# A change to a kernel

A Trainium2 kernel in Tile for eight cores. Each change is traced through the code before it is run; then its result is given, and at the end why.

## The inputs

From the reference program:

~~~python
kernel_name = 'mk_conv_preact_d1_conv_nchw256_efd0a5'
_drawn_inputs = setup_float32
def setup_float32(seed: int = 0):
    np.random.seed(seed)
    _w = jnp.asarray
    def _rec_inputs():
        import jax
        import jax.numpy as jnp
        _gk = jax.random.key(0)
        x = -0.0003957 + 1 * jax.random.normal(jax.random.fold_in(_gk, 1), (16, 256, 56, 56), jnp.float32)
        return x
    x = _rec_inputs()
    def _L0_conv_setup():
        import jax, jax.numpy as jnp
        import numpy as np
        OFFSETS8 = ((0, 1), (0, -1), (1, 0), (-1, 0), (1, 1), (1, -1), (-1, 1), (-1, -1))
        DIRS = 8
        key = jax.random.key(0)
        k1, k2, k3, k4 = jax.random.split(key, 4)
        B, C, H, W = (16, 256, 56, 56)
        x = jax.random.normal(k1, (B, C, H, W), dtype=jnp.float32)
        dw_weight = jax.random.normal(k2, (C, 1, 3, 3), dtype=jnp.float32) * 0.1
        pw_weight = jax.random.normal(k3, (DIRS * C, C), dtype=jnp.float32) * 0.05
        pw_bias = jax.random.normal(k4, (DIRS * C,), dtype=jnp.float32) * 0.01
        return {'x': x, 'dw_weight': dw_weight, 'pw_weight': pw_weight, 'pw_bias': pw_bias}
    _L0_conv_all = _L0_conv_setup()
    _L0_conv_in = {k: v for k, v in _L0_conv_all.items() if k in ('dw_weight', 'pw_weight', 'pw_bias', )}
    del _L0_conv_all
    return {
        "x": x,
        "L0_conv_dw_weight": _L0_conv_in["dw_weight"],
        "L0_conv_pw_weight": _L0_conv_in["pw_weight"],
        "L0_conv_pw_bias": _L0_conv_in["pw_bias"],
    }
def setup_float32(seed=0):
    import zlib
    import numpy as np
    out = dict(_drawn_inputs(seed))
    spreads = {}
    factors = {}
    for name, (base, spread) in spreads.items():
        noise = np.random.default_rng([zlib.crc32(name.encode()), seed]).standard_normal(out[name].shape)
        drawn = base * np.exp(spread * noise) if base else spread * noise
        out[name] = jnp.asarray(drawn.astype(out[name].dtype))
    for name, factor in factors.items():
        out[name] = (out[name] * factor).astype(out[name].dtype)
    return out
def setup_inputs():
    return {k: jnp.asarray(v).astype(jnp.bfloat16) for k, v in setup_float32(0).items()}
~~~

## The kernel

This version passes the check below.

~~~python
import contextlib
import ml_dtypes
import numpy as np
import concourse.bass as bass
import concourse.replica_groups as rg_lib
from concourse import mybir
from concourse.libnrt import ArmIdentity
BF = mybir.dt.bfloat16
F32 = mybir.dt.float32
ACT = mybir.ActivationFunctionType
ALU = mybir.AluOpType
ENG = mybir.EngineType
W = 56
CR = 14
CN = CR * W
BN = CN // 2
NPX = 2 * CN
DIRS = [[0, 4, 6], [1, 5, 7], [2], [3], [4], [5], [6], [7]]
SGN = [1.0, -1.0, 1.0, -1.0, 1.0, 1.0, -1.0, -1.0]
def input_shard_spec():
    return {"x": (("core_a", "core_b", "hbm"), None, None, None)}
def pair_view(v, stride):
    n = v.shape[1]
    w = v.unsqueeze(1).broadcast_to([128, 2, n])
    l = [list(t) for t in w.ap]
    l[1][0] = stride
    return bass.AP(v.tensor, v.offset, l)
def kernel(tc, ins, outs):
    nc = tc.nc
    x = ins["x"].rearrange("b c h w -> b c (h w)")
    dw = ins["L0_conv_dw_weight"].rearrange("c o kh kw -> c (o kh) kw")
    pw = ins["L0_conv_pw_weight"].rearrange("(i h p) c -> h p i c", h=2, p=128)
    pb = ins["L0_conv_pw_bias"].rearrange("(n p) -> n p", p=128)
    out = outs[0].rearrange("b c h w -> b c (h w)")
    arms = [ArmIdentity(k, n=128) for k in range(128)]
    pa_of = {a.logical: a.pa for a in arms}
    eye = np.eye(128, dtype=np.float32)
    grp = np.kron(np.eye(16, dtype=np.float32), np.full((8, 8), 0.125, np.float32))
    m32 = np.tile(np.eye(32, dtype=np.float32), (4, 1))
    msk = np.zeros((128, 1), np.float32)
    msk[105:114] = -1.0
    fold = np.zeros((128, 16), np.float32)
    for k in range(8):
        for i in DIRS[k]:
            for h in range(2):
                fold[2 * i + h, 8 * h + k] = SGN[k]
    const = np.concatenate([eye, -eye, grp, m32, msk, fold, np.zeros((128, 1), np.float32)], axis=1)
    const_d = nc.inline_tensor(const.astype(ml_dtypes.bfloat16))
    ind = np.zeros((32, 3, CR, W), np.float32)
    for t in range(3):
        for y in range(CR):
            rt = 0 if (t == 0 and y == 0) else 2 if (t == 2 and y == CR - 1) else 1
            for q in (0, 9):
                ind[q + 3 * rt, t, y, 0] = 1.0
                ind[q + 3 * rt + 1, t, y, 1 : W - 1] = 1.0
                ind[q + 3 * rt + 2, t, y, W - 1] = 1.0
    ind_d = nc.inline_tensor(ind.reshape(32, 3, CN).astype(ml_dtypes.bfloat16))
    units = [
        (0, 0, 0, 2), (0, 0, 2, 4), (0, 1, 0, 4), (0, 0, 4, 8), (0, 1, 4, 8),
        (1, 0, 0, 4), (1, 1, 0, 4), (1, 0, 4, 6), (1, 0, 6, 8), (1, 1, 4, 6), (1, 1, 6, 7), (1, 1, 7, 8),
    ]
    NU = len(units)
    SBU = {4: (0, 4), 6: (0, 4), 9: (0, 2), 10: (2, 3), 11: (3, 4)}
    FREE = {6: 5, 9: 8}
    with (
        tc.sbuf_pool(name="const", bufs=1) as cp,
        tc.sbuf_pool(name="work", bufs=2) as wp,
        tc.psum_pool(name="psum", bufs=4) as pp,
        contextlib.ExitStack() as stack,
    ):
        sbst = cp.tile([128, 7 * 4 * BN], BF, name="sbst")
        stages = []
        for k, (b, h, g0, g1) in enumerate(units):
            n = BN * (g1 - g0)
            if k in SBU:
                s0, s1 = SBU[k]
                stages.append(
                    sbst[:, 7 * BN * s0 : 7 * BN * s1].rearrange("p (s f) -> p s f", s=7)
                )
            else:
                stages.append(nc.dram_tensor("stage%d" % k, [7, 128, n], BF)[:].rearrange("s p f -> p s f"))
        cc = stack.enter_context(tc.collective(
            replica_groups=[list(range(8))],
            shared_outs=[sbst[:], *(stages[k] for k in range(NU) if k not in SBU)],
            sems=NU + len(FREE),
        ))
        stack.enter_context(
            tc.manual_schedule(engines={ENG.PE, ENG.Activation, ENG.DVE, ENG.Pool, ENG.SP})
        )
        def ps_tile():
            return pp.tile([128, 2, 512], F32, tag="ps", name="ps")
        cst = cp.tile([128, const.shape[1]], BF, name="cst")
        cf = cp.tile([128, 257], F32, name="cf")
        X = [cp.tile([128, 2, 58 * W], BF, name="X%d" % b) for b in range(2)]
        XC = [cp.tile([128, 8, CN], BF, name="XC%d" % t) for t in range(3)]
        dwc = cp.tile([96, 8, 3], BF, name="dwc")
        dws = cp.tile([128, 2, 9], BF, name="dws")
        braw = cp.tile([16, 128], BF, name="braw")
        Wt = cp.tile([128, 2, 2, 8, 128], BF, name="Wt")
        Wc = cp.tile([128, 8, 4, 32], BF, name="Wc")
        bs = cp.tile([128, 16], F32, name="bs")
        KT = cp.tile([128, 256], F32, name="KT")
        dk = cp.tile([128, 2, 32], F32, name="dk")
        da = cp.tile([128, 2, 3, 3], F32, name="da")
        warm = cp.tile([128, 1], F32, name="warm")
        mh = cp.tile([128, 2], F32, name="mh")
        IDF, GF, MSK = cf[:, 0:128], cf[:, 128:256], cf[96:128, 256:257]
        IDB = {1.0: cst[:, 0:128], -1.0: cst[:, 128:256]}
        M32 = cst[0:96, 384:416]
        FOLD = cst[0:16, 417:433]
        def load_xc(b, c, k0=0, k1=8):
            t = 0 if c == 0 else 2 if c == 3 else 1
            src = x[b].rearrange("(k c) f -> c k f", c=32)
            for d in range(3):
                lo = CR * c + d - 1
                clo, chi = max(lo, 0), min(lo + CR, W)
                nc.sync.dma_start(
                    out=XC[t][32 * d : 32 * d + 32, k0:k1, (clo - lo) * W : (chi - lo) * W],
                    in_=src[:, k0:k1, clo * W : chi * W],
                )
        def load_ind(t):
            nc.sync.dma_start(
                out=XC[t][96:128, :, :], in_=ind_d[:, t].unsqueeze(1).broadcast_to([32, 8, CN])
            )
        def m_tile():
            return wp.tile([128, 2 * NPX], BF, tag="m", name="m", bufs=7)
        wraw = {}
        def load_w(h):
            wraw[h] = m_tile()[:, 0:2048].rearrange("p (i c) -> p i c", c=256)
            nc.sync.dma_start(out=wraw[h], in_=pw[h])
        def load_xc_sb(b, c):
            t = 0 if c == 0 else 2 if c == 3 else 1
            for d in range(3):
                lo = CR * c + d - 1
                clo, chi = max(lo, 0), min(lo + CR, W)
                dst = XC[t][32 * d : 32 * d + 32].rearrange("p (h j) f -> p h j f", j=4)
                for j in range(4):
                    nc.sync.dma_start(
                        out=dst[:, :, j, (clo - lo) * W : (chi - lo) * W],
                        in_=X[b][32 * j : 32 * j + 32, :, W + clo * W : W + chi * W],
                    )
        def dummies(n):
            ps = ps_tile()
            for i in range(n):
                nc.tensor.matmul(ps[:, i % 2, 0:384], lhsT=cst[:, 0:128], rhs=cst[:, 0:384], start=True, stop=True)
        def wraps(b):
            nc.gpsimd.tensor_copy(out=X[b][:, :, 0:W], in_=X[b][:, :, 56 * W : 57 * W])
            nc.gpsimd.tensor_copy(out=X[b][:, :, 57 * W : 58 * W], in_=X[b][:, :, W : 2 * W])
        def prep_w(h, kh):
            pt = ps_tile()
            pf = pt[:].rearrange("p a (k m) -> p (a k) m", m=128)
            for k in range(8):
                for n, i in enumerate(DIRS[k]):
                    nc.tensor.matmul(
                        pf[:, k],
                        lhsT=wraw[h][:, i, 128 * kh : 128 * kh + 128],
                        rhs=IDB[SGN[k]],
                        start=(n == 0),
                        stop=(n == len(DIRS[k]) - 1),
                    )
            nc.scalar.activation(out=Wt[:, h, kh].rearrange("p (a k) m -> p a (k m)", a=2), in_=pt[:], func=ACT.Copy)
        S = [dict(), dict()]
        def st_alloc(b):
            s = S[b]
            s["st"] = cp.tile([128, 2, 7, 6], F32, name="st%d" % b)
            s["mv"] = cp.tile([128, 2, 2], F32, name="mv%d" % b)
            s["e2"] = cp.tile([128, 2], F32, name="e2%d" % b)
            s["gm"] = cp.tile([128, 2, 2], F32, name="gm%d" % b)
            s["vr"] = cp.tile([128, 2], F32, name="vr%d" % b)
            s["rs"] = cp.tile([128, 2], F32, name="rs%d" % b)
            s["t1"] = cp.tile([128, 256], F32, name="t1%d" % b)
            s["hi"] = cp.tile([128, 256], BF, name="hi%d" % b)
        def st_bits(b, lo, hi):
            for z in range(lo, hi):
                h, q = divmod(z, 7)
                nc.vector.bn_stats(out=S[b]["st"][:, h, q], in_=X[b][:, h, W + 448 * q : W + 448 * q + 448])
        def st_dve(b):
            s = S[b]
            for h in range(2):
                nc.vector.bn_aggr(out=s["mv"][:, h], in_=s["st"][:, h])
            nc.vector.tensor_tensor(out=s["e2"][:], in0=s["mv"][:, :, 0], in1=s["mv"][:, :, 0], op=ALU.mult)
            nc.vector.tensor_tensor(out=s["mv"][:, :, 1], in0=s["e2"][:], in1=s["mv"][:, :, 1], op=ALU.add)
        def st_pe(b):
            s = S[b]
            ps = s["ps"] = ps_tile()
            nc.tensor.matmul(
                ps[:, 0, 0:4], lhsT=GF, rhs=s["mv"][:].rearrange("p h t -> p (h t)"), start=True, stop=True
            )
            nc.vector.tensor_copy(out=s["gm"][:].rearrange("p h t -> p (h t)"), in_=ps[:, 0, 0:4])
            for h in range(2):
                nc.tensor.matmul(
                    ps[96:128, 1, 128 * h : 128 * h + 128],
                    lhsT=s["mv"][:, h, 0:1].broadcast_to([128, 32]),
                    rhs=GF,
                    start=True,
                    stop=True,
                    tile_position=(0, 96),
                )
        def st_fin(b):
            s = S[b]
            gm, vr, t1, hi = s["gm"], s["vr"], s["t1"], s["hi"]
            nc.vector.tensor_tensor(out=vr[:], in0=gm[:, :, 0], in1=gm[:, :, 0], op=ALU.mult)
            nc.vector.tensor_tensor(out=vr[:], in0=gm[:, :, 1], in1=vr[:], op=ALU.subtract)
            nc.vector.tensor_scalar(out=vr[:], in0=vr[:], scalar1=0.0, scalar2=1e-5, op0=ALU.max, op1=ALU.add)
            nc.gpsimd.tensor_tensor(out=s["rs"][:], in0=vr[:], in1=mh[:], op=ALU.pow)
            nc.vector.tensor_tensor(out=t1[96:128], in0=s["ps"][96:128, 1, 0:256], in1=KT[96:128], op=ALU.mult)
            nc.vector.tensor_copy(out=hi[96:128], in_=t1[96:128])
            nc.vector.scalar_tensor_tensor(
                out=Wc[96:128, :, 2 + b, :],
                in0=hi[96:128].rearrange("p (k m) -> p k m", m=32),
                scalar=MSK,
                in1=t1[96:128].rearrange("p (k m) -> p k m", m=32),
                op0=ALU.mult,
                op1=ALU.add,
            )
        xs = {}
        def scale_x(b, h):
            t = xs[b, h] = wp.tile([128, 58 * W], BF, tag="xs", name="xs")
            s = S[b]
            nc.vector.tensor_scalar(
                out=t[:], in0=X[b][:, h], scalar1=s["gm"][:, h, 0:1], scalar2=s["rs"][:, h : h + 1],
                op0=ALU.subtract, op1=ALU.mult,
            )
        dif = {}
        def diff_v(b, r, h, eng):
            y0 = 2 * CR * r
            v = wp.tile([128, 29 * W], BF, tag="V", name="V")
            t = xs[b, h]
            eng.tensor_tensor(
                out=v[:], in0=t[:, y0 * W : (y0 + 29) * W], in1=t[:, (y0 + 1) * W : (y0 + 30) * W], op=ALU.subtract
            )
            dif[b, r, h, 0] = v
        def diff_h(b, r, h):
            n = 30 * W
            y0 = 2 * CR * r
            hp = wp.tile([128, 2, n], BF, tag="HP", name="HP")
            t = xs[b, h][:, y0 * W : y0 * W + n]
            x3 = t.rearrange("p (a w) -> p a w", w=W)
            h3 = hp[:, 0].rearrange("p (a w) -> p a w", w=W)
            nc.gpsimd.tensor_tensor(out=hp[:, 0, 1:n], in0=t[:, 0 : n - 1], in1=t[:, 1:n], op=ALU.subtract)
            nc.gpsimd.tensor_tensor(out=h3[:, :, 0], in0=x3[:, :, W - 1], in1=x3[:, :, 0], op=ALU.subtract)
            dif[b, r, h, 1] = hp
        def diff_hr(b, r, h):
            n = 30 * W
            hp = dif[b, r, h, 1]
            h3 = hp[:, 0].rearrange("p (a w) -> p a w", w=W)
            r3 = hp[:, 1].rearrange("p (a w) -> p a w", w=W)
            nc.gpsimd.tensor_copy(out=hp[:, 1, 0 : n - 1], in_=hp[:, 0, 1:n])
            nc.gpsimd.tensor_copy(out=r3[:, :, W - 1], in_=h3[:, :, 0])
        hts = {}
        cps = {}
        def conv_pe(b, c, g, late=False):
            xc = XC[0 if c == 0 else 2 if c == 3 else 1]
            if g == 0:
                hts[b, c] = wp.tile([128, 2, CN], BF, tag="h", name="ht", bufs=4)
            ps = cps[b, c, g] = ps_tile()
            for dx in (1, 0, 2):
                for q in range(2):
                    for j in range(4):
                        kk = 128 if dx == 1 and not late else 96
                        xin = xc[0:kk, 4 * g + j, q * BN : q * BN + BN].rearrange("p (a w) -> p a w", w=W)
                        po = ps[32 * j : 32 * j + 32, q, 0:BN].rearrange("p (a w) -> p a w", w=W)
                        if dx == 0:
                            xin, po = xin[:, :, 0 : W - 1], po[:, :, 1:W]
                        elif dx == 2:
                            xin, po = xin[:, :, 1:W], po[:, :, 0 : W - 1]
                        nc.tensor.matmul(
                            po,
                            lhsT=Wc[0:kk, 4 * g + j, (2 + b) if dx == 1 else dx // 2],
                            rhs=xin,
                            start=(dx == 1),
                            stop=(dx == 2 and not late),
                            tile_position=(0, 32 * j),
                        )
        def conv_mean(b, c, g):
            xc = XC[0 if c == 0 else 2 if c == 3 else 1]
            ps = cps[b, c, g]
            for q in range(2):
                for j in range(4):
                    nc.tensor.matmul(
                        ps[32 * j : 32 * j + 32, q, 0:BN],
                        lhsT=Wc[96:128, 4 * g + j, 2 + b],
                        rhs=xc[96:128, 4 * g + j, q * BN : q * BN + BN],
                        start=False,
                        stop=True,
                        tile_position=(96, 32 * j),
                    )
        def conv_act(b, c, g):
            nc.scalar.activation(
                out=hts[b, c][:, g].rearrange("p (q f) -> p q f", q=2),
                in_=cps[b, c, g][:, :, 0:BN],
                func=ACT.Gelu,
                scale=S[b]["rs"][:, g : g + 1],
            )
        def conv(b, c, g):
            conv_pe(b, c, g)
            conv_act(b, c, g)
        fsem = {z: cc.sems[NU + i] for i, z in enumerate(FREE)}
        def send(k, o):
            b, h, g0, g1 = units[k]
            sl = slice(g0 * BN, g1 * BN)
            ch = slice(128 * h, 128 * h + 128)
            for arm in tc.SwitchCoreId([ENG.Pool, ENG.SP], n=128):
                me = arm.logical % 8
                root = pa_of[arm.logical - me]
                if me:
                    if k in FREE:
                        nf = rg_lib.get_dma_mask_from_physical(root.phys, arm.pa.phys)
                        cc.wait_inc(
                            fsem[k],
                            bin(nf).count("1"),
                            acquire_for_writing=[sbst[:]],
                            block_collective=True,
                        )
                    cc.remote_dma(
                        stages[k][:, me - 1, :],
                        o,
                        remote_sem=cc.sems[k],
                        pid=root.pnc,
                        routing_id=root.rid,
                        dma_engine_mask=rg_lib.get_dma_mask_from_physical(arm.pa.phys, root.phys),
                    )
                else:
                    if k == 0:
                        cc.wait_entry_barrier(synchronizes=[sbst[:], *(stages[z] for z in range(NU) if z not in SBU)])
                    for z, at in FREE.items():
                        if at == k:
                            for s in range(1, 8):
                                dst = pa_of[arm.logical + s]
                                cc.remote_sem_update(
                                    fsem[z],
                                    pid=dst.pnc,
                                    routing_id=dst.rid,
                                    dma_engine_mask=rg_lib.get_dma_mask_from_physical(root.phys, dst.phys),
                                    release=[sbst[:]],
                                )
                    cnt = sum(
                        bin(rg_lib.get_dma_mask_from_physical(pa_of[arm.logical + s].phys, root.phys)).count("1")
                        for s in range(1, 8)
                    )
                    nc.sync.dma_start(out=out[b, ch, sl], in_=o)
                    cc.wait_inc(cc.sems[k], cnt, acquire=[stages[k]])
                    nc.sync.dma_start(
                        out=out[2 + b : 16 : 2, ch, sl].rearrange("s p f -> p s f"),
                        in_=stages[k],
                    )
        def unit(u, prev, hooks):
            b, h, g0, g1 = units[u]
            r = g0 // 4
            n = BN * (g1 - g0)
            yo = BN * (g0 - 4 * r)
            grps = [(c, max(g0 - 2 * c, 0), min(g1 - 2 * c, 2)) for c in range(g0 // 2, (g1 + 1) // 2)]
            v, hp = dif[b, r, h, 0], dif[b, r, h, 1]
            views = [
                pair_view(v[:, yo : yo + n], W),
                hp[:, :, yo + W : yo + W + n],
                pair_view(hp[:, 0, yo : yo + n], 2 * W),
                pair_view(hp[:, 1, yo : yo + n], 2 * W),
            ]
            ms = []
            o = wp.tile([128, NPX], BF, tag="o", name="o", bufs=3)[:, 0:n]
            for p in range(4):
                m = m_tile()[:, 0 : 2 * n].rearrange("p (a f) -> p a f", a=2)
                ms.append(m)
                for k in (2 * p, 2 * p + 1):
                    for c, qa, qb in grps:
                        ps = ps_tile()
                        for kh in range(2):
                            for q in range(qa, qb):
                                nc.tensor.matmul(
                                    ps[:, q, 0:BN],
                                    lhsT=Wt[:, h, kh, k],
                                    rhs=hts[b, c][:, kh, q * BN : q * BN + BN],
                                    start=(kh == 0),
                                    stop=(kh == 1),
                                )
                        nc.scalar.activation(
                            out=m[:, k % 2, (2 * c + qa - g0) * BN : (2 * c + qb - g0) * BN].rearrange(
                                "p (q f) -> p q f", f=BN
                            ),
                            in_=ps[:, qa:qb, 0:BN],
                            func=ACT.Identity,
                            bias=bs[:, 8 * h + k : 8 * h + k + 1],
                        )
                for f in hooks.get((p, 0), []):
                    f()
                nc.vector.tensor_tensor(out=m, in0=m, in1=views[p], op=ALU.mult)
                for f in hooks.get((p, 1), []):
                    f()
                if p == 0 and u:
                    send(u - 1, prev)
                    for f in hooks.get("send", []):
                        f()
                if p == 1:
                    xv = X[b][:, h, W + g0 * BN : W + g1 * BN]
                    nc.vector.tensor_tensor(out=ms[0], in0=ms[0], in1=ms[1], op=ALU.add)
                    nc.gpsimd.tensor_tensor(out=o, in0=ms[0][:, 1], in1=xv, op=ALU.add)
                    if u < NU - 2:
                        nc.gpsimd.tensor_tensor(out=o, in0=o, in1=ms[0][:, 0], op=ALU.add)
                if p == 2:
                    acc = ms[2][:, 0]
                    nc.vector.tensor_tensor(out=acc, in0=acc, in1=ms[2][:, 1], op=ALU.add)
                    if u >= NU - 2:
                        nc.vector.tensor_tensor(out=acc, in0=acc, in1=ms[0][:, 0], op=ALU.add)
                        nc.vector.tensor_tensor(out=o, in0=o, in1=acc, op=ALU.add)
                if p == 3:
                    nc.vector.tensor_tensor(out=ms[3][:, 0], in0=ms[3][:, 0], in1=ms[3][:, 1], op=ALU.add)
                    if u < NU - 2:
                        nc.vector.tensor_tensor(out=ms[3][:, 0], in0=ms[3][:, 0], in1=acc, op=ALU.add)
                    nc.vector.tensor_tensor(out=o, in0=o, in1=ms[3][:, 0], op=ALU.add)
                for f in hooks.get((p, 2), []):
                    f()
            return o
        for h in range(2):
            for q in range(2):
                nc.sync.dma_start(
                    out=X[0][:, h, W + q * NPX : W + q * NPX + NPX],
                    in_=x[0, 128 * h : 128 * h + 128, q * NPX : q * NPX + NPX],
                )
        nc.scalar.dma_start(out=cst[:], in_=const_d[:])
        nc.scalar.dma_start(out=dws[:], in_=dw.rearrange("(h p) a b -> p h (a b)", p=128))
        for d in range(3):
            nc.scalar.dma_start(out=dwc[32 * d : 32 * d + 32], in_=dw[:, d, :].rearrange("(k c) b -> c k b", c=32))
        nc.scalar.dma_start(out=braw[:], in_=pb)
        st_alloc(0)
        st_alloc(1)
        nc.gpsimd.memset(warm[:], 0.0)
        nc.gpsimd.memset(mh[:], -0.5)
        nc.gpsimd.memset(XC[0][0:32, :, 0:W], 0.0)
        nc.gpsimd.memset(XC[2][64:96, :, CN - W : CN], 0.0)
        nc.gpsimd.memset(dk[:], 0.0)
        nc.scalar.activation(out=warm[:], in_=warm[:], func=ACT.Gelu)
        nc.gpsimd.tensor_copy(out=cf[:, 0:128], in_=cst[:, 0:128])
        nc.gpsimd.tensor_copy(out=cf[:, 128:256], in_=cst[:, 256:384])
        nc.gpsimd.tensor_copy(out=cf[:, 256:257], in_=cst[:, 416:417])
        w9 = dws[:].rearrange("p h (a b) -> p h a b", b=3)
        add = lambda o, a, c: nc.gpsimd.tensor_tensor(out=o, in0=a, in1=c, op=ALU.add)
        add(da[:, :, 0], w9[:, :, 1], w9[:, :, 2])
        add(da[:, :, 2], w9[:, :, 0], w9[:, :, 1])
        add(da[:, :, 1], da[:, :, 0], w9[:, :, 0])
        k9 = dk[:, :, 0:9].rearrange("p h (a b) -> p h a b", b=3)
        add(k9[:, :, :, 0], da[:, :, :, 1], da[:, :, :, 2])
        add(k9[:, :, :, 2], da[:, :, :, 0], da[:, :, :, 1])
        add(k9[:, :, :, 1], k9[:, :, :, 0], da[:, :, :, 0])
        nc.gpsimd.tensor_copy(out=dk[:, :, 9:18], in_=dk[:, :, 0:9])
        for s, dx in enumerate((0, 2, 1, 1)):
            nc.gpsimd.tensor_tensor(
                out=Wc[0:96, :, s, :],
                in0=M32.unsqueeze(1).broadcast_to([96, 8, 32]),
                in1=dwc[:, :, dx : dx + 1].broadcast_to([96, 8, 32]),
                op=ALU.mult,
            )
        wraps(0)
        load_w(0)
        load_xc(0, 0, 0, 4)
        load_xc(0, 0, 4, 8)
        load_ind(0)
        load_xc(0, 1)
        load_ind(1)
        load_w(1)
        dummies(8)
        ps = ps_tile()
        for h in range(2):
            nc.tensor.matmul(
                ps[96:128, 0, 128 * h : 128 * h + 128], lhsT=dk[:, h], rhs=IDF, start=True, stop=True,
                tile_position=(0, 96),
            )
        nc.tensor.matmul(ps[:, 1, 0:16], lhsT=braw[:], rhs=FOLD, start=True, stop=True)
        nc.scalar.activation(out=KT[96:128], in_=ps[96:128, 0, 0:256], func=ACT.Copy, scale=-1.0)
        nc.scalar.activation(out=bs[:], in_=ps[:, 1, 0:16], func=ACT.Copy)
        dummies(6)
        prep_w(0, 0)
        prep_w(0, 1)
        st_bits(0, 0, 14)
        st_dve(0)
        st_pe(0)
        conv_pe(0, 0, 0, late=True)
        conv_pe(0, 0, 1, late=True)
        st_fin(0)
        for g in range(2):
            conv_mean(0, 0, g)
            conv_act(0, 0, g)
        scale_x(0, 0)
        diff_h(0, 0, 0)
        diff_hr(0, 0, 0)
        diff_v(0, 0, 0, nc.vector)
        for h in range(2):
            nc.sync.dma_start(out=X[1][:, h, W : 57 * W], in_=x[1, 128 * h : 128 * h + 128, :])
        load_ind(2)
        load_xc_sb(0, 3)
        load_xc_sb(1, 0)
        L = lambda f, *a: (lambda: f(*a))
        hooks = [dict() for _ in units]
        hooks[0][1, 0] = [L(conv, 0, 1, 0)]
        hooks[0][1, 1] = [L(scale_x, 0, 1)]
        hooks[0][2, 0] = [L(conv, 0, 1, 1), L(load_xc_sb, 0, 2)]
        hooks[1][1, 0] = [L(prep_w, 1, 0)]
        hooks[1][2, 0] = [L(prep_w, 1, 1)]
        hooks[1][0, 1] = [L(diff_h, 0, 0, 1)]
        hooks[1]["send"] = [L(diff_hr, 0, 0, 1)]
        hooks[1][1, 2] = [L(diff_v, 0, 0, 1, nc.vector), L(wraps, 1)]
        hooks[1][2, 2] = [L(st_bits, 1, 0, 2)]
        hooks[1][3, 2] = [L(st_bits, 1, 2, 4)]
        hooks[2][0, 0] = [L(conv, 0, 3, 0)]
        hooks[2][0, 1] = [L(diff_h, 0, 1, 0)]
        hooks[2]["send"] = [L(diff_hr, 0, 1, 0), L(diff_v, 0, 1, 0, nc.gpsimd)]
        hooks[2][1, 0] = [L(conv, 0, 3, 1)]
        hooks[2][0, 2] = [L(st_bits, 1, 4, 6)]
        hooks[2][1, 2] = [L(st_bits, 1, 6, 9)]
        hooks[2][2, 0] = [L(conv, 0, 2, 0)]
        hooks[2][2, 2] = [L(st_bits, 1, 9, 12)]
        hooks[2][3, 0] = [L(conv, 0, 2, 1), L(load_xc_sb, 1, 1), L(load_xc_sb, 1, 3)]
        hooks[2][3, 2] = [L(st_bits, 1, 12, 14), L(st_dve, 1)]
        hooks[3][1, 0] = [L(st_pe, 1)]
        hooks[3][0, 1] = [L(diff_h, 0, 1, 1)]
        hooks[3]["send"] = [L(diff_hr, 0, 1, 1), L(diff_v, 0, 1, 1, nc.gpsimd)]
        hooks[3][1, 1] = [L(st_fin, 1)]
        hooks[3][2, 2] = [L(scale_x, 1, 0)]
        hooks[4][0, 0] = [L(conv, 1, 0, 0)]
        hooks[4][0, 1] = [L(diff_h, 1, 0, 0)]
        hooks[4]["send"] = [L(diff_hr, 1, 0, 0), L(diff_v, 1, 0, 0, nc.gpsimd)]
        hooks[4][1, 0] = [L(conv, 1, 0, 1)]
        hooks[4][1, 2] = [L(scale_x, 1, 1)]
        hooks[4][2, 0] = [L(conv, 1, 1, 0)]
        hooks[4][3, 0] = [L(conv, 1, 1, 1), L(load_xc_sb, 1, 2)]
        hooks[5][0, 1] = [L(diff_h, 1, 0, 1)]
        hooks[5]["send"] = [L(diff_hr, 1, 0, 1), L(diff_v, 1, 0, 1, nc.gpsimd)]
        hooks[5][1, 0] = [L(conv, 1, 3, 0)]
        hooks[5][2, 0] = [L(conv, 1, 3, 1)]
        hooks[6][0, 1] = [L(diff_h, 1, 1, 0)]
        hooks[6]["send"] = [L(diff_hr, 1, 1, 0), L(diff_v, 1, 1, 0, nc.gpsimd)]
        hooks[6][1, 0] = [L(conv, 1, 2, 0)]
        hooks[6][2, 0] = [L(conv, 1, 2, 1)]
        hooks[7][0, 1] = [L(diff_h, 1, 1, 1)]
        hooks[7]["send"] = [L(diff_hr, 1, 1, 1), L(diff_v, 1, 1, 1, nc.gpsimd)]
        prev = None
        for u in range(NU):
            prev = unit(u, prev, hooks[u])
        send(NU - 1, prev)
~~~

## The check

Each version is built for the chip and then run in the instruction-level simulator with its race detector on. The run must end, and the outputs must be finite and agree with the reference within bounds. A version can fail by a data race, a semaphore race, a deadlock, NaN or inf, wrong values, a read of memory that it has not written, or a refusal by the build. The simulator fills memory that was never written with NaN and refuses most reads of bytes that still belong to an earlier tile. Tile gives a tile its slot at its first write; tiles of one tag take their slots in the order in which the code first writes them, while other ready work may be reordered; a deadlock over slots is found when the kernel is built.

## Change 1, to the kernel above

~~~diff
--- before.py
+++ after.py
@@ -60,15 +60,14 @@
         (1, 0, 0, 4), (1, 1, 0, 4), (1, 0, 4, 6), (1, 0, 6, 8), (1, 1, 4, 6), (1, 1, 6, 7), (1, 1, 7, 8),
     ]
     NU = len(units)
-    SBU = {4: (0, 4), 6: (0, 4), 9: (0, 2), 10: (2, 3), 11: (3, 4)}
-    FREE = {6: 5, 9: 8}
+    SBU = {7: (0, 2), 8: (2, 4), 9: (4, 6), 10: (6, 7), 11: (7, 8)}
     with (
         tc.sbuf_pool(name="const", bufs=1) as cp,
         tc.sbuf_pool(name="work", bufs=2) as wp,
         tc.psum_pool(name="psum", bufs=4) as pp,
         contextlib.ExitStack() as stack,
     ):
-        sbst = cp.tile([128, 7 * 4 * BN], BF, name="sbst")
+        sbst = cp.tile([128, 7 * 8 * BN], BF, name="sbst")
         stages = []
         for k, (b, h, g0, g1) in enumerate(units):
             n = BN * (g1 - g0)
@@ -82,7 +81,7 @@
         cc = stack.enter_context(tc.collective(
             replica_groups=[list(range(8))],
             shared_outs=[sbst[:], *(stages[k] for k in range(NU) if k not in SBU)],
-            sems=NU + len(FREE),
+            sems=NU,
         ))
         stack.enter_context(
             tc.manual_schedule(engines={ENG.PE, ENG.Activation, ENG.DVE, ENG.Pool, ENG.SP})
@@ -90,7 +89,8 @@
         def ps_tile():
             return pp.tile([128, 2, 512], F32, tag="ps", name="ps")
         cst = cp.tile([128, const.shape[1]], BF, name="cst")
-        cf = cp.tile([128, 257], F32, name="cf")
+        cf = cp.tile([128, 129], F32, name="cf")
+        idf = wp.tile([128, 128], F32, tag="o", name="idf", bufs=2)
         X = [cp.tile([128, 2, 58 * W], BF, name="X%d" % b) for b in range(2)]
         XC = [cp.tile([128, 8, CN], BF, name="XC%d" % t) for t in range(3)]
         dwc = cp.tile([96, 8, 3], BF, name="dwc")
@@ -104,7 +104,7 @@
         da = cp.tile([128, 2, 3, 3], F32, name="da")
         warm = cp.tile([128, 1], F32, name="warm")
         mh = cp.tile([128, 2], F32, name="mh")
-        IDF, GF, MSK = cf[:, 0:128], cf[:, 128:256], cf[96:128, 256:257]
+        IDF, GF, MSK = idf[:], cf[:, 0:128], cf[96:128, 128:129]
         IDB = {1.0: cst[:, 0:128], -1.0: cst[:, 128:256]}
         M32 = cst[0:96, 384:416]
         FOLD = cst[0:16, 417:433]
@@ -123,7 +123,7 @@
                 out=XC[t][96:128, :, :], in_=ind_d[:, t].unsqueeze(1).broadcast_to([32, 8, CN])
             )
         def m_tile():
-            return wp.tile([128, 2 * NPX], BF, tag="m", name="m", bufs=7)
+            return wp.tile([128, 2 * NPX], BF, tag="m", name="m", bufs=6)
         wraw = {}
         def load_w(h):
             wraw[h] = m_tile()[:, 0:2048].rearrange("p (i c) -> p i c", c=256)
@@ -160,16 +160,18 @@
                     )
             nc.scalar.activation(out=Wt[:, h, kh].rearrange("p (a k) m -> p a (k m)", a=2), in_=pt[:], func=ACT.Copy)
         S = [dict(), dict()]
+        t1 = cp.tile([128, 256], F32, name="t1")
+        hi = cp.tile([128, 256], BF, name="hi")
+        st = cp.tile([128, 2, 7, 6], F32, name="st")
         def st_alloc(b):
             s = S[b]
-            s["st"] = cp.tile([128, 2, 7, 6], F32, name="st%d" % b)
+            s["st"] = st
             s["mv"] = cp.tile([128, 2, 2], F32, name="mv%d" % b)
             s["e2"] = cp.tile([128, 2], F32, name="e2%d" % b)
             s["gm"] = cp.tile([128, 2, 2], F32, name="gm%d" % b)
             s["vr"] = cp.tile([128, 2], F32, name="vr%d" % b)
             s["rs"] = cp.tile([128, 2], F32, name="rs%d" % b)
-            s["t1"] = cp.tile([128, 256], F32, name="t1%d" % b)
-            s["hi"] = cp.tile([128, 256], BF, name="hi%d" % b)
+            s["t1"], s["hi"] = t1, hi
         def st_bits(b, lo, hi):
             for z in range(lo, hi):
                 h, q = divmod(z, 7)
@@ -295,7 +297,6 @@
         def conv(b, c, g):
             conv_pe(b, c, g)
             conv_act(b, c, g)
-        fsem = {z: cc.sems[NU + i] for i, z in enumerate(FREE)}
         def send(k, o):
             b, h, g0, g1 = units[k]
             sl = slice(g0 * BN, g1 * BN)
@@ -304,14 +305,6 @@
                 me = arm.logical % 8
                 root = pa_of[arm.logical - me]
                 if me:
-                    if k in FREE:
-                        nf = rg_lib.get_dma_mask_from_physical(root.phys, arm.pa.phys)
-                        cc.wait_inc(
-                            fsem[k],
-                            bin(nf).count("1"),
-                            acquire_for_writing=[sbst[:]],
-                            block_collective=True,
-                        )
                     cc.remote_dma(
                         stages[k][:, me - 1, :],
                         o,
@@ -323,17 +316,6 @@
                 else:
                     if k == 0:
                         cc.wait_entry_barrier(synchronizes=[sbst[:], *(stages[z] for z in range(NU) if z not in SBU)])
-                    for z, at in FREE.items():
-                        if at == k:
-                            for s in range(1, 8):
-                                dst = pa_of[arm.logical + s]
-                                cc.remote_sem_update(
-                                    fsem[z],
-                                    pid=dst.pnc,
-                                    routing_id=dst.rid,
-                                    dma_engine_mask=rg_lib.get_dma_mask_from_physical(root.phys, dst.phys),
-                                    release=[sbst[:]],
-                                )
                     cnt = sum(
                         bin(rg_lib.get_dma_mask_from_physical(pa_of[arm.logical + s].phys, root.phys)).count("1")
                         for s in range(1, 8)
@@ -344,6 +326,8 @@
                         out=out[2 + b : 16 : 2, ch, sl].rearrange("s p f -> p s f"),
                         in_=stages[k],
                     )
+        OGRP = [(0, 1), (2,), (3,), (4,), (5,), (6,), (7, 8), (9, 10, 11)]
+        ot = {}
         def unit(u, prev, hooks):
             b, h, g0, g1 = units[u]
             r = g0 // 4
@@ -358,9 +342,16 @@
                 pair_view(hp[:, 1, yo : yo + n], 2 * W),
             ]
             ms = []
-            o = wp.tile([128, NPX], BF, tag="o", name="o", bufs=3)[:, 0:n]
+            og = next(i for i, v in enumerate(OGRP) if u in v)
+            if u == OGRP[og][0]:
+                ot[og] = wp.tile([128, NPX], BF, tag="o", name="o", bufs=2)
+            ob = BN * (g0 - units[OGRP[og][0]][2])
+            o = ot[og][:, ob : ob + n]
+            per = NPX // n
             for p in range(4):
-                m = m_tile()[:, 0 : 2 * n].rearrange("p (a f) -> p a f", a=2)
+                if p % per == 0:
+                    mt = m_tile()
+                m = mt[:, 2 * n * (p % per) : 2 * n * (p % per + 1)].rearrange("p (a f) -> p a f", a=2)
                 ms.append(m)
                 for k in (2 * p, 2 * p + 1):
                     for c, qa, qb in grps:
@@ -430,9 +421,9 @@
         nc.gpsimd.memset(XC[2][64:96, :, CN - W : CN], 0.0)
         nc.gpsimd.memset(dk[:], 0.0)
         nc.scalar.activation(out=warm[:], in_=warm[:], func=ACT.Gelu)
-        nc.gpsimd.tensor_copy(out=cf[:, 0:128], in_=cst[:, 0:128])
-        nc.gpsimd.tensor_copy(out=cf[:, 128:256], in_=cst[:, 256:384])
-        nc.gpsimd.tensor_copy(out=cf[:, 256:257], in_=cst[:, 416:417])
+        nc.gpsimd.tensor_copy(out=IDF, in_=cst[:, 0:128])
+        nc.gpsimd.tensor_copy(out=GF, in_=cst[:, 256:384])
+        nc.gpsimd.tensor_copy(out=cf[:, 128:129], in_=cst[:, 416:417])
         w9 = dws[:].rearrange("p h (a b) -> p h a b", b=3)
         add = lambda o, a, c: nc.gpsimd.tensor_tensor(out=o, in0=a, in1=c, op=ALU.add)
         add(da[:, :, 0], w9[:, :, 1], w9[:, :, 2])
~~~

### Trace

1. The diff, in its order.
 - `SBU` now maps units 7 to 11 to disjoint ranges of `sbst`; `FREE` is deleted; `sbst` doubles to 7*8*392 = 21952 bf16. Units 4 and 6 fall to DRAM stages, while 7 and 8 leave DRAM.
 - `sems=NU`: the two free semaphores are gone.
 - `cf` shrinks to 129 columns; `idf` is a new tile on tag "o" in the work pool; `IDF`, `GF`, `MSK` are re-pointed.
 - Tag "m" goes from 7 to 6 slots.
 - `t1`, `hi`, `st` become one tile each for both images.
 - `fsem`, the peers' `wait_inc` on it and the root's `remote_sem_update` loop are removed.
 - `OGRP`, `ot`: one "o" tile per group of units, 2 slots instead of 3.
 - `mt`: one "m" tile holds `per` products.
 - The three constant copies write the new views.

2. Stage ranges. BN = 392. `sbst[:, 7 * BN * s0 : 7 * BN * s1]` gives unit 7 columns 0..5488, unit 8 5488..10976, unit 9 10976..16464, unit 10 16464..19208, unit 11 19208..21952. Widths s1-s0 are 2, 2, 2, 1, 1, and g1-g0 of units 7 to 11 is 2, 2, 2, 1, 1, so each `rearrange("p (s f) -> p s f", s=7)` gives f = n. No two units share a byte, and the last end equals the tile width.

3. Does dropping the FREE handshake expose a reuse? Earlier, unit 6 overwrote unit 4's range (0,4), and unit 9 overwrote part of unit 6's. Now every range is written by peers for one unit only and read once after `cc.wait_inc(cc.sems[k], cnt, acquire=[stages[k]])`. Nothing is written twice, so the permission guarded nothing that remains. `block_collective=True` went with the same wait. What else that flag orders is not printed, but no remaining stage needs an order between units, since each has its own `cc.sems[k]`, k = 0..11, within 12 semaphores. No use of `FREE` or `fsem` is left in the printed code. Closed by the disjoint ranges of step 2.

4. Could a peer write `sbst` before the root is ready? Both `shared_outs` and the entry barrier's `synchronizes` list `sbst[:]` and every stage `if k not in SBU`. The comprehensions use the new SBU, so stage4 and stage6 are included and 7 and 8 are covered by `sbst`. The root waits the barrier in `send(0)`, called in unit 1. No local instruction writes `sbst`, so nothing local competes.

5. Space, in bytes per partition, padded to 32. Constants: sbst 43904, cst 896, cf 544, X 25984, XC 37632, dwc 64, dws 64, braw 256, Wt 8192, Wc 2048, bs 64, KT 1024, dk 256, da 96, warm 32, mh 32, t1 1024, hi 512, st 352, ten small statistics tiles 320: total 123296. Work: m 6*6272 = 37632, xs 12992, V 2*3264 = 6528, HP 13440, h 12544, o 2*3136 = 6272: total 89408. Sum 212704. The Trainium skill's SBUF page gives 224 KiB less a 16 KiB descriptor scratch, or 208 KiB = 212992. That leaves 288 bytes: it fits, with little slack. Any further reservation by the collective object is not printed.

6. The new `idf`. `nc.gpsimd.tensor_copy(out=IDF, in_=cst[:, 0:128])` is its first write, and the two matmuls with `rhs=IDF` are its readers, before unit 0. 512 bytes fit the 3136-byte slot. `GF` is written at cf[:, 0:128] from cst 256:384 (grp), and the mask at column 128 from cst 416. `MSK = cf[96:128, 128:129]` matches. All are fp32 SBUF operands, as the fp32 matmul partner `dk` requires of `IDF`. Every name is written before its first read.

7. Slots of "o", two of them: idf A, ot[0] (units 0, 1) B, ot[1] (unit 2) A, ot[2] (unit 3) B, ot[3] A, ot[4] B, ot[5] (unit 6) A, ot[6] (units 7, 8) B, ot[7] (units 9, 10, 11) A. Does any first write wait on a later send? ot[1] needs the IDF matmuls, long issued. ot[2] is first written at p = 1 of unit 3 and needs `send(1)`, which stands at p = 0 of unit 2. ot[6], in unit 7 at p = 1, needs `send(5)`, at p = 0 of unit 6. ot[7], in unit 9, needs `send(6)`, in unit 7. Every release precedes the claim in code order. On the root, the SP issues `out[b, ch, sl]` from `o` before the wait for that unit. A preceding unit's wait needs only peers, which no longer wait on the root inside these units. No cycle.

8. Offsets in "o". `ob = BN * (g0 - units[OGRP[og][0]][2])`: unit 0 gives 0..784, unit 1 784..1568; unit 7 0, unit 8 784; unit 9 0..784, unit 10 784..1176, unit 11 1176..1568. Is unit 1 writing while `send(0)` reads the same tile? Yes, but at 784..1568 against 0..784. The bytes are disjoint, so no order is needed.

9. The "m" packing. `per = NPX // n` is 1, 2 or 4. For n = 784, p = 0 takes 0..1568 and p = 1 takes 1568..3136, then p = 2 opens a new tile. For n = 392, p = 3 takes 2352..3136. The width 3136 is met exactly, and `p % per == 0` holds at p = 0, so `mt` is always bound. ACT fills p = 1's slice while DVE multiplies p = 0's in place: different bytes. `ms[0]` and `ms[1]` in one tile remain separate operands.

10. Six "m" slots. wraw[0] takes s0, wraw[1] s1, unit 0 s2 and s3, unit 1 s4 and s5. Unit 2's first tile needs wraw[0], done with `prep_w(0, 1)`. A middle trip: unit 3 needs four slots; the two from unit 1 and then unit 2's earliest, whose last readers are in unit 2. Later units hold at most four. Each claim follows its release in code, so the ACT wait always points backwards.

11. Shared statistics tiles. `st_bits(1, 0, 2)` at unit 1 overwrites `st`, whose last image-0 reader is `bn_aggr` in `st_dve(0)`, before unit 0. Both are DVE, and the same tile object carries the dependency. `t1` and `hi` are written and read only by `st_fin`, image 0 before the units and image 1 in unit 3 at (1, 1). The Trainium skill's VectorE page warns that the DRAIN does not make a same-engine read after write safe; these are accesses to tracked tiles, so Tile supplies the semaphores. All 14 slices of `st` are rewritten before `st_dve(1)`, so no old value is folded in.
 Could `st_bits(b, lo, hi)` collide with the new `hi`? Its `hi` is a parameter, local to it. The `v` in the `next(...)` generator is likewise scoped, leaving `dif`'s `v` alone.

12. Operands for units 4, 6, 7, 8 change memory only. The root's final DMA of `stages[k]` is a [128, 7, n] view with dim 0 as partitions in SBUF, later steps inside the row, as the DMA page asks.

13. Weighing. No fault found. The riskiest new access is the peers' remote write of units 7 to 11 into `sbst` without a permission; `SBU = {7: (0, 2), 8: (2, 4), 9: (4, 6), 10: (6, 7), 11: (7, 8)}` closes it, because no range is reused. The remaining doubt is the 288-byte margin, a refusal by the build if something unseen is reserved. The forecast is that the version passes.

Verdict before the run: it passes the check (chance of passing: 84 in 100).

### Result

The version passed the check.

## Why change 1 passed

A near version was refused by the build:

~~~text
ValueError: Not enough space for pool "work" with 87.3125 kb per partition, max_allocated=0 in MemoryType.SB. There was 86.59375 kb per partition left
Pool allocated at kernel.py:81
~~~

From that version to this one:

~~~diff
--- before.py
+++ after.py
@@ -90,5 +90,6 @@
             return pp.tile([128, 2, 512], F32, tag="ps", name="ps")
         cst = cp.tile([128, const.shape[1]], BF, name="cst")
-        cf = cp.tile([128, 257], F32, name="cf")
+        cf = cp.tile([128, 129], F32, name="cf")
+        idf = wp.tile([128, 128], F32, tag="o", name="idf", bufs=2)
         X = [cp.tile([128, 2, 58 * W], BF, name="X%d" % b) for b in range(2)]
         XC = [cp.tile([128, 8, CN], BF, name="XC%d" % t) for t in range(3)]
@@ -104,5 +105,5 @@
         warm = cp.tile([128, 1], F32, name="warm")
         mh = cp.tile([128, 2], F32, name="mh")
-        IDF, GF, MSK = cf[:, 0:128], cf[:, 128:256], cf[96:128, 256:257]
+        IDF, GF, MSK = idf[:], cf[:, 0:128], cf[96:128, 128:129]
         IDB = {1.0: cst[:, 0:128], -1.0: cst[:, 128:256]}
         M32 = cst[0:96, 384:416]
@@ -162,7 +163,8 @@
         t1 = cp.tile([128, 256], F32, name="t1")
         hi = cp.tile([128, 256], BF, name="hi")
+        st = cp.tile([128, 2, 7, 6], F32, name="st")
         def st_alloc(b):
             s = S[b]
-            s["st"] = cp.tile([128, 2, 7, 6], F32, name="st%d" % b)
+            s["st"] = st
             s["mv"] = cp.tile([128, 2, 2], F32, name="mv%d" % b)
             s["e2"] = cp.tile([128, 2], F32, name="e2%d" % b)
@@ -420,7 +422,7 @@
         nc.gpsimd.memset(dk[:], 0.0)
         nc.scalar.activation(out=warm[:], in_=warm[:], func=ACT.Gelu)
-        nc.gpsimd.tensor_copy(out=cf[:, 0:128], in_=cst[:, 0:128])
-        nc.gpsimd.tensor_copy(out=cf[:, 128:256], in_=cst[:, 256:384])
-        nc.gpsimd.tensor_copy(out=cf[:, 256:257], in_=cst[:, 416:417])
+        nc.gpsimd.tensor_copy(out=IDF, in_=cst[:, 0:128])
+        nc.gpsimd.tensor_copy(out=GF, in_=cst[:, 256:384])
+        nc.gpsimd.tensor_copy(out=cf[:, 128:129], in_=cst[:, 416:417])
         w9 = dws[:].rearrange("p h (a b) -> p h a b", b=3)
         add = lambda o, a, c: nc.gpsimd.tensor_tensor(out=o, in0=a, in1=c, op=ALU.add)
~~~

It holds because the doubled `sbst` still fits. The rule is the allocator's, shown by the message: a pool must fit in what is left per partition.

The near version's "work" pool asked for 87.3125 KiB, 89408 bytes, and found 86.59375 KiB, 88672 bytes: 736 bytes short.

The differing lines return 864 bytes. `cf` goes from 257 to 129 fp32 columns, 1056 to 544 bytes padded, saving 512. One shared `st` replaces two tiles of 336 bytes, 352 padded, saving 352. The identity moves to `idf = wp.tile([128, 128], F32, tag="o", name="idf", bufs=2)`. That costs the pool nothing: tiles of one tag share slots sized to the largest, and 512 bytes lie inside 3136. The pool therefore stays at 89408 against 89536 left, a likely margin of 128 bytes.

The savings bring two reuses. `idf` has its last readers, the `rhs=IDF` matmuls, issued before unit 0, so unit 2 can take that slot. `st` is read for image 0 by `st_dve(0)`, before unit 0, and first rewritten by `st_bits(1, 0, 2)` in unit 1.

Dropping the free handshake is sound because the new `SBU` gives units 7 to 11 disjoint ranges; in the kernel before, units 4, 6 and 9 to 11 shared bytes and `FREE` protected them.

The trace in hindsight. The forecast was right. Step 5 decided it, with steps 6, 7 and 11 closing the two reuses and steps 2 and 3 the removed handshake.

Step 5 is false in "That leaves 288 bytes", repeated in step 13 as "288-byte margin". The pool sum 89408 matches the message, but 88672 + 864 is 89536, which leaves 128. The constants do total 123296, so the builder had 212832 bytes for both pools, 160 below the 212992 taken from the SBUF page.

The pass settles the doubt about an unseen reservation. Step 3 left open what else `block_collective=True` orders; it also holds this collective's later sends, signals and waits, and no remaining stage needs that.

To carry over. When a change enlarges one on-chip buffer and pays by sharing others, add up both pools padded, then find the last reader before each shared slot's next write. Treat a margin of a few hundred bytes as uncertain, since the builder may hold back a little more than the SBUF page's figure.
